# A change to a kernel

A Trainium2 kernel in raw Bass. Each change is traced through the code before it is run; then its result is given, and at the end why.

## The inputs

From the reference program:

~~~python
kernel_name = 'mk_recurrent_d1_jaxref_r8_2b962f'
~~~

The reference program's inputs, by name, type and shape:

~~~text
L0_attn_x: float32 [16, 256, 128]
L0_attn_wq: float32 [32, 4, 4]
L0_attn_wk: float32 [32, 4, 4]
L0_attn_wv: float32 [32, 4, 4]
L0_attn_wi: float32 [4, 384]
L0_attn_bi: float32 [4]
L0_attn_wf: float32 [4, 384]
L0_attn_bf: float32 [4]
L0_attn_ln_w: float32 [128]
L0_ffn_router_w: float32 [128, 8]
L0_ffn_router_b: float32 [8]
L0_ffn_w1: float32 [8, 128, 1024]
L0_ffn_b1: float32 [8, 1024]
L0_ffn_w2: float32 [8, 512, 128]
L0_ffn_b2: float32 [8, 128]
~~~

## The kernel

This version passes the check below. Parts that the changes do not touch are left out, as marked.

~~~python
import itertools
from contextlib import ExitStack
import concourse.bass as bass
from concourse import mybir
F32 = mybir.dt.float32
F32R = mybir.dt.float32r
BF16 = mybir.dt.bfloat16
I32 = mybir.dt.int32
ALU = mybir.AluOpType
ACT = mybir.ActivationFunctionType
AX = mybir.AxisListType
P = 128
def mlstm_moe_block(nc, x, wq, wk, wv, wi, bi, wf, bf, ln_w, router_w, router_b, w1, b1, w2, b2, out):
    B, S, D = x.shape
    NTOK = B * S
    T = NTOK // P
    NH = bi.shape[0]
    DH = D // NH
    DA = DH + 1
    E = w1.shape[0]
    H2 = w1.shape[2]
    HID = H2 // 2
    HC = HID // P
    R = B * NH
    NBLK = T + E - 1
    NX = 4
    CH = 3
    assert NBLK % CH == 0 and S == 2 * P and D == P and R == 64
    NCH = NBLK // CH
    XG = 8
    TG = T // XG
    NV = (T + 2) // 3
    DVE_VL = (3, 5, 7, 8, 10)
    GS = 8
    FORGET = 3
    PICK_BANK = (2, 3, 3, 4)
    PICK_COL = (0, 0, S, 0)
    NBS = B // 4
    RIGHTS = {0: ((1, 2), (1, 3))}
    RIGHTS.update({b: ((2 + (b - 1) // 4, (b - 1) % 4),) for b in range(1, 4 * (NBS - 2) + 1)})
    NEG = -1.0e30
    GROUPS = [(0, 4), (4, 4), (8, 4), (12, 4)]
    NPC = 8
    TP = T // NPC
    NSTEPS = 25
    SQUARES_AT = {1: (0, 1), 8: (2,), 9: (3,), 16: (4,), 17: (5,), 24: (6,), 25: (7,)}
    SCAT_AT = [0, 0] + [b for b in range(2, 14) for _ in range(2 if b in (2, 3, 4, 5, 7, 9) else 3)]
    assert len(SCAT_AT) == T
    GT = 8
    EPS_LN = 1e-5
    EPS_N = 1e-8
    NL = E + 2 * NH
    VL = D + NL
    BIG = 3.0e38
    xs_dram = nc.dram_tensor("xs_sorted", (NBLK * P, D), F32).ap()
    y_dram = nc.dram_tensor("y_tokens", (NTOK, D), F32).ap()
    nrow_dram = nc.dram_tensor("negated_rows", (E, H2), F32).ap()
    x_t = x.rearrange("b (k p) d -> p (b k) d", p=P)
    y_t = y_dram.rearrange("(b p k) d -> p b (k d)", p=P, k=2)
    x_pairs = x.rearrange("b (p k) d -> p b (k d)", k=2)
    out_t = out.rearrange("b (p k) d -> p b (k d)", k=2)
    ctx = ExitStack()
    with ctx:
        def sb(name, shape, dt=F32):
            return ctx.enter_context(nc.sbuf_tensor(name, shape, dt))
        def sem(name):
            return ctx.enter_context(nc.semaphore(name))
        x_sb = sb("x_sb", [P, T, D])
        xn = sb("xn", [P, T, D])
        xnT = sb("xnT", [P, NTOK])
        u_all = sb("u_all", [P, T, NH, DA])
        w1_sb = sb("w1_sb", [P, E, H2])
        yg = w1_sb[:, :, :].rearrange("p e h -> p (e h)")[:, 0:T * D].rearrange("p (t d) -> p t d", d=D)
        wc = sb("wc", [P, 3, H2])
        xsT = sb("xsT", [P, 2, D])
        w2_sb = sb("w2_sb", [P, E * HC * D])
        xs_sb = sb("xs_sb", [P, NX, CH, D])
        ident = sb("ident", [P, P])
        ident_bf = sb("ident_bf", [P, P], BF16)
        tril = sb("tril", [P, P], BF16)
        ones_bf = sb("ones_bf", [P, P], BF16)
        zeros = sb("zeros", [P, S])
# ... lines 83 to 96 left out
        NR = 64
# ... lines 98 to 125 left out
        idx = sb("idx", [P, NBLK], I32)
# ... lines 127 to 154 left out
        ys_sb = ffn[:, 0:2 * CH * D].rearrange("p (i n d) -> p i n d", i=2, n=CH)
        yb = ffn[:, 6 * D:8 * D].rearrange("p (i d) -> p i d", i=2)
        sy = ffn[:, 8 * D:10 * D].rearrange("p (i d) -> p i d", i=2)
# ... lines 158 to 162 left out
        head_bank = ctx.enter_context(nc.psum_tensor("head_bank", [P, NH, 512], F32))
        bank = [ctx.enter_context(nc.psum_tensor(f"bank{i}", [P, 512], F32)) for i in (0, 1, 6, 7)]
        bank[2:2] = [head_bank[:, h, :] for h in range(NH)]
        xT_bank = [bank[i] for i in (0, 1, 6, 7)]
        def rows_bank(j):
            return bank[4][:, 0:P] if j >= 2 else bank[7][:, (2 + j) * P:(3 + j) * P]
# ... lines 169 to 171 left out
        s_yb = sem("s_yb")
        s_xna = sem("s_xna")
        s_xnp = sem("s_xnp")
        s_zero = sem("s_zero")
# ... lines 176 to 194 left out
        s_scat = sem("s_scat")
        s_bexp = sem("s_bexp")
        s_wc = sem("s_wc")
# ... lines 198 to 200 left out
        s_sc = sem("s_sc")
# ... lines 202 to 209 left out
        s_uu = sem("s_uu")
        s_yp = sem("s_yp")
        s_ye = sem("s_ye")
        s_yst = [sem(f"s_yst{i}") for i in range(NX)]
        s_yg = [sem(f"s_yg{i}") for i in range(NPC)]
        s_norm = sem("s_norm")
        s_sy = sem("s_sy")
        s_id = sem("s_id")
        s_fina = sem("s_fina")
        s_sum = sem("s_sum")
        s_sq = sem("s_sq")
        s_prod = sem("s_prod")
        s_out = sem("s_out")
# ... lines 223 to 258 left out
        s_idx = sem("s_idx")
# ... lines 260 to 265 left out
        s_ind = sem("s_ind")
        s_tri = sem("s_tri")
        s_cnt0 = sem("s_cnt0")
        s_maskc = sem("s_maskc")
        s_lc = sem("s_lc")
        s_uones = sem("s_uones")
        s_xone = sem("s_xone")
        s_xr = sem("s_xr")
        s_gamma = sem("s_gamma")
        NSMALL = 7
        block = ctx.enter_context(nc.Block())
        @block.sync
        def _(sp):
            def pairs_of(rows, g):
                return rows[:, g * TP:(g + 1) * TP, :].rearrange("p (b k) d -> p b (k d)", k=2)
            for i in range(XG):
                sp.dma_start(x_sb[:, i * TG:(i + 1) * TG, :], x_t[:, i * TG:(i + 1) * TG, :]).then_inc(s_x[i], 16)
            sp.dma_start(last_rows, w1[:, D - 1, :]).then_inc(s_lr, 16)
            for e in range(E):
                sp.dma_start(w1_sb[:, e, :], w1[e]).then_inc(s_w1, 16)
            sp.wait_ge(s_neg, 1)
            sp.dma_start(nrow_dram, last_rows).then_inc(s_nr, 16)
            blank = b2_sb[:, :, :].rearrange("p e d -> p (e d)")
            rows_of_p = xs_dram.rearrange("(p n) d -> p (n d)", p=P)
            whole = NBLK * D // (E * D)
            sp.wait_ge(s_pz, 1)
            sp.dma_start(rows_of_p[:, 0:whole * E * D].rearrange("p (n c) -> p n c", n=whole),
                         blank.unsqueeze(1).to_broadcast([P, whole, E * D])).then_inc(s_fill, 16)
            sp.dma_start(rows_of_p[:, whole * E * D:NBLK * D], blank[:, 0:NBLK * D - whole * E * D]).then_inc(s_fill, 16)
            sp.wait_ge(s_w1, 16 * E)
            sp.dma_start(w1_sb[P - 1:P, :, :], b1.unsqueeze(0)).then_inc(s_b1, 16)
            sp.wait_ge(s_sc, 6)
            sp.dma_start(w2_sb[:, :].rearrange("p (e c d) -> p e c d", e=E, c=HC),
                         w2.rearrange("e (c p) d -> p e c d", p=P)).then_inc(s_w2, 16)
            sp.wait_ge(s_fill, 32)
            sp.dma_start(b2_sb[:, :, :], b2.partition_broadcast(P)).then_inc(s_w2, 16)
            sp.wait_ge(s_scat, 16 * T)
            for c in range(NCH):
                if c >= NX:
                    sp.wait_ge(s_xsp, (c - NX + 1) * CH)
                    sp.wait_ge(s_idx, c - NX + 1)
                sp.dma_start(xs_sb[:, c % NX, :, :],
                             xs_dram[c * CH * P:(c + 1) * CH * P, :].rearrange("(n p) d -> p n d", p=P)).then_inc(s_xs[c % NX], 16)
                if c == NX + 1:
                    sp.wait_ge(s_sc, B)
                    for g in range(NPC):
                        sp.dma_start(pairs_of(x_sb, g), x_pairs[:, g * TP // 2:(g + 1) * TP // 2, :]).then_inc(s_xr, 16)
            for i in range(NX):
                sp.wait_ge(s_yst[i], 16 * CH * len(range(i, NCH, NX)))
            for g in range(NPC):
                sp.dma_start(pairs_of(yg, g), y_t[:, g * TP // 2:(g + 1) * TP // 2, :]).then_inc(s_yg[g], 16)
            for g in range(NPC):
                sp.wait_ge(s_fina, g + 1)
                sp.dma_start(out_t[:, g * TP // 2:(g + 1) * TP // 2, :], pairs_of(yg, g)).then_inc(s_out, 16)
            sp.wait_ge(s_out, 16 * NPC)
        @block.gpsimd
        def _(pool):
            pool.memset(zeros[:, :], 0.0).then_inc(s_zero, 1)
            pool.memset(ident[:, :], 0.0).then_inc(s_const, 1)
            pool.memset(block4[:, :], 1.0).then_inc(s_const, 1)
            pool.memset(center[:, :, :], -1.0 / DH).then_inc(s_const, 1)
            pool.wait_ge(s_const, 3)
            pool.affine_select(out=ident[:, :], in_=ident[:, :], compare_op=ALU.not_equal, fill=1.0,
                               base=0, pattern=[[-1, P]], channel_multiplier=1).then_inc(s_const, 1)
            b4 = block4[:, :].rearrange("p (g o) -> p g o", o=4)
# ... lines 331 to 343 left out
            for n in (2, 0, 1):
                pool.tensor_tensor(natbd[:, n, :].rearrange("p (g i) -> p g i", i=4),
                                   block4[:, :].rearrange("p (g i) -> p g i", i=4),
                                   nat[:, n, :].unsqueeze(1).to_broadcast([P, P // 4, 4]), ALU.mult).then_inc(s_nat, 1)
            def normalised(g):
                pool.wait_ge(s_rsq, g + 1)
                for t in (GS * g + 3, GS * g + 6, GS * g + 7):
                    pool.tensor_scalar(xn[:, t, :], x_sb[:, t, :], rstd[:, t:t + 1], nmr[:, t:t + 1],
                                       ALU.mult, ALU.add).then_inc(s_xnp, 1)
            normalised(0)
            pool.wait_ge(s_pz, 2)
            for x in range(2):
                for n in range(3):
                    q0 = 12 * x + 4 * n
                    cells = pick[:, :, n, :].rearrange("p j (i q) -> p j i q", q=32)[:, :, :, q0:q0 + NH]
                    pool.tensor_copy(cells, ident[:, R * x:R * (x + 1)].rearrange("p (h j i) -> p j i h", h=NH, i=4)).then_inc(s_pick, 1)
            pool.memset(u_all[:, :, :, 0:1], 1.0).then_inc(s_uones, 1)
            pool.memset(triones[:, :], 1.0).then_inc(s_tri, 1)
            pool.memset(maskn[:, :, :], 0.0).then_inc(s_maskc, 1)
# ... lines 363 to 371 left out
            pool.iota(desc8[:, :], [[-1, E]], base=E, channel_multiplier=0,
                      allow_small_or_imprecise_dtypes=True).then_inc(s_cnt0, 1)
            pool.iota(blk_start[:, :], [[P, NBLK]], base=0, channel_multiplier=0,
                      allow_small_or_imprecise_dtypes=True).then_inc(s_cnt0, 1)
            pool.iota(blk_pos[:, :], [[P, NBLK]], base=0, channel_multiplier=1,
                      allow_small_or_imprecise_dtypes=True).then_inc(s_cnt0, 1)
            normalised(2)
            pool.wait_ge(s_maskc, 1)
            pool.affine_select(out=maskn[:, :, :], in_=maskn[:, :, :], compare_op=ALU.is_ge, fill=NEG,
                               base=0, pattern=[[0, NH], [1, P]], channel_multiplier=-1).then_inc(s_maskc, 1)
            pool.tensor_copy(ident_bf[:, :], ident[:, :]).then_inc(s_maskc, 1)
            normalised(3)
            pool.memset(xsT[:, :, :], 1.0).then_inc(s_xone, 1)
            pool.wait_ge(s_small, 16 * 4)
            pool.tensor_scalar(gamma[:, :], gamma[:, :], 1.0, None, ALU.add).then_inc(s_gamma, 1)
            last_of_head = gamma[:, :].rearrange("p (h d) -> p h d", h=NH)[:, :, DH - 1:DH]
            pool.wait_ge(s_gamma, 1)
            pool.tensor_scalar(last_of_head, last_of_head, -1.0, None, ALU.mult).then_inc(s_gamma, 1)
            pool.wait_ge(s_nr, 16)
            pool.wait_ge(s_w1, 16 * E)
# ... lines 392 to 394 left out
            pool.wait_ge(s_xT, T // 4)
            pool.iota(xn[:, :, D - 1:D].bitcast(I32), [[P, T], [0, 1]], base=0, channel_multiplier=1).then_inc(s_id, 1)
            pool.wait_ge(s_id, 1)
            pool.wait_ge(s_fill, 32)
            pool.wait_ge(s_pos, 1)
            for t in range(T):
                if SCAT_AT[t] != (SCAT_AT[t - 1] if t else 0):
                    pool.wait_ge(s_sc, SCAT_AT[t])
                pool.indirect_dma_start(xs_dram, bass.IndirectOffsetOnAxis(ap=pos[:, t:t + 1], axis=0),
                                        xn[:, t, :], None).then_inc(s_scat, 16)
            for j in range(NBLK):
                pool.wait_ge(s_ye, j + 1)
                pool.wait_ge(s_idx, j // CH + 1)
                pool.indirect_dma_start(y_dram, bass.IndirectOffsetOnAxis(ap=idx[:, j:j + 1], axis=0),
                    ys_sb[:, j // CH % 2, j % CH, :], None, bounds_check=NTOK - 1, oob_is_err=False).then_inc(s_yst[j // CH % NX], 16)
        @block.scalar
        def _(act):
            act.dma_start(nat[:, 2, :], wv.rearrange("h o i -> (h o) i")).then_inc(s_wsmall, 16)
            act.dma_start(gates_raw[0:NH, :], wf).then_inc(s_wsmall, 16)
            act.dma_start(gates_raw[NH:2 * NH, :], wi).then_inc(s_wsmall, 16)
            act.dma_start(wvl[:, D:D + E], router_w).then_inc(s_wsmall, 16)
            act.dma_start(nat[:, 0, :], wq.rearrange("h o i -> (h o) i")).then_inc(s_wsmall, 16)
            act.dma_start(nat[:, 1, :], wk.rearrange("h o i -> (h o) i")).then_inc(s_wsmall, 16)
            def rsqrt_start(g):
                gt = slice(GS * g, GS * (g + 1))
                act.wait_ge(s_var, g + 1)
                act.activation(ra[:, gt], veps[:, gt], ACT.Sqrt).then_inc(s_y0, 1)
            def normalised(g):
                act.wait_ge(s_rsq, g + 1)
                for t in (GS * g + 1, GS * g + 2, GS * g + 5):
                    act.activation(xn[:, t, :], x_sb[:, t, :], ACT.Identity, scale=rstd[:, t:t + 1],
                                   bias=nmr[:, t:t + 1]).then_inc(s_xna, 1)
            def xT_copy(q):
                act.wait_ge(s_xT, q + 1)
                act.activation(xnT[:, q * 512:(q + 1) * 512], xT_bank[q % 4][:, :], ACT.Copy).then_inc(s_xTe, 1)
            def evac_vl(c):
                n = min(3, T - 3 * c)
                act.wait_ge(s_vl, c + 1)
                src = bank[2 + c % 4][:, 0:n * VL].rearrange("p (t c) -> p t c", c=VL)
                act.activation(lgt[:, 3 * c:3 * c + n, :], src[:, :, D:VL], ACT.Copy)
                act.activation(u_all[:, 3 * c:3 * c + n, :, 1:DH],
                               src[:, :, 0:D].rearrange("p t (h d) -> p t h d", h=NH)[:, :, :, 0:DH - 1], ACT.Copy).then_inc(s_vla, 1)
            act.preload_act_table_set("sqrt_and_others")
            rsqrt_start(0)
# ... lines 439 to 442 left out
            act.wait_ge(s_wT, 1)
            act.activation(wvl[:, 0:D], bank[4][:, P:2 * P], ACT.Copy).then_inc(s_wts, 1)
            act.activation(wvl[:, D + E:VL], bank[4][:, 2 * P:2 * P + 2 * NH], ACT.Copy).then_inc(s_wts, 1)
            act.activation(wqk[:, :], bank[4][:, 0:P], ACT.Copy, scale=float(DH) ** -0.5).then_inc(s_wts, 1)
            rsqrt_start(1)
            xT_copy(0)
# ... lines 449 to 451 left out
            act.wait_ge(s_lr, 16)
            act.activation(last_rows, last_rows, ACT.Copy, scale=-1.0).then_inc(s_neg, 1)
            rsqrt_start(2)
            xT_copy(2)
# ... lines 456 to 469 left out
            def evac_q(c):
                act.wait_ge(s_q, c + 1)
                act.activation(q_all[:, c * 512:(c + 1) * 512], xT_bank[c % 4][:, :], ACT.Copy).then_inc(s_qe, 1)
            act.wait_ge(s_f, 1)
            act.activation(f_abs, f_tok, ACT.Abs).then_inc(s_e, 1)
# ... lines 475 to 480 left out
            act.wait_ge(s_gg2, 1)
            act.activation(gs[:, 0, :], bank[5][0:R, 0:S], ACT.Copy).then_inc(s_gs, 1)
            act.wait_ge(s_grest, 1)
            act.activation(gs[:, 1, :], grest, ACT.Copy).then_inc(s_gs, 1)
            evac_q(4)
            evac_q(5)
            def pick_copy(j, n):
                act.wait_ge(s_picked, j + 1)
                act.activation(sel[:, j:j + n, :].rearrange("p j s -> p (j s)"), bank[2 + j][:, 0:n * S], ACT.Copy).then_inc(s_sel, 1)
            def right_rows(j, h):
                act.activation(right[:, h, j, :], sel[:, j, :], ACT.Identity, scale=rmask[:, 0, h:h + 1],
                               bias=rmask[:, 1, h:h + 1]).then_inc(s_rt, 1)
# ... lines 493 to 498 left out
            act.wait_ge(s_picked, 3)
            act.activation(sel[:, 3, :], bank[4][:, 0:S], ACT.Copy).then_inc(s_seld, 1)
            act.wait_ge(s_sel, 2)
            def forget_row():
                act.wait_ge(s_fd, 1)
                act.activation(fdiff, fdiff, ACT.Exp).then_inc(s_flr, 1)
            def decay(b, m):
                act.wait_ge(s_ld, 3 * b + m + 1)
                if b >= 2:
                    act.wait_ge(s_cm, 2 * (b - 1))
                act.activation(dm[:, b % 2, :, m, :], bank[(3 * b + m) % 2][:, :].rearrange("p (h t) -> p h t", h=NH),
                               ACT.Exp).then_inc(s_dm, 1)
            def evac_u(b):
                act.wait_ge(s_ut, b + 1)
                if b >= 1:
                    act.wait_ge(s_o, b)
                act.activation(uTs[:, :], bank[6][:, 0:S], ACT.Copy).then_inc(s_ute, 1)
            def outputs(b):
                act.wait_ge(s_o, b + 1)
                if b == FORGET:
                    act.activation(tm[:, :, :], bank[7][:, 3 * P:3 * P + 2 * R].rearrange("p (k r) -> p k r", k=2), ACT.Copy).then_inc(s_tm, 1)
                act.activation(u_all[:, 2 * b:2 * b + 2, :, 0:DH],
                               bank[7][:, 0:2 * D].rearrange("p (k h d) -> p k h d", k=2, h=NH), ACT.Copy).then_inc(s_oe, 1)
            def copy_w(j):
                e = act.value_load(bexp_i[0:1, j:j + 1], min_val=0, max_val=E - 1)
                if j >= 3:
                    act.wait_ge(s_h, j - 2)
                act.activation(wc[:, j % 3, HID:H2], w1_sb[:, bass.ds(e, 1), HID:H2], ACT.Copy).then_inc(s_wc, 1)
            def evac_xs(j):
                act.wait_ge(s_xsp, j + 1)
                if j >= 2:
                    act.wait_ge(s_h, j - 1)
                act.activation(xsT[0:P - 1, j % 2, :], bank[4][0:P - 1, 0:P], ACT.Copy).then_inc(s_xse, 1)
            def first_xs():
                act.wait_ge(s_xone, 1)
                act.wait_ge(s_xsp, 2)
                act.activation(xsT[0:P - 1, :, :].rearrange("p j t -> p (j t)"), bank[7][0:P - 1, 2 * P:4 * P], ACT.Copy).then_inc(s_xse, 2)
            def squares(i):
                g, half = i // 2, i % 2
                b0, nb = GROUPS[g]
                t0 = half * GT // 2
                act.wait_ge(s_ut, B)
                act.wait_ge(s_lc, (b0 + nb) // 2)
                if g >= 2:
                    act.wait_ge(s_norm, NSTEPS * (g - 1))
                act.activation(sqs[g % 2][:, t0:t0 + GT // 2, :, :],
                               u_all[:, 2 * b0 + t0:2 * b0 + t0 + GT // 2, :, 1:DA], ACT.Square).then_inc(s_sq, 1)
            def gate(j):
                act.wait_ge(s_hg, j + 1)
                if j >= 2:
                    act.wait_ge(s_uu, j - 1)
                act.activation(sg[:, j % 2, :, :].rearrange("p c t -> p (c t)"), bank[2 * (j % 2) + 1][:, :],
                               ACT.Sigmoid).then_inc(s_th, 1)
            def sigmoid(j):
                act.wait_ge(s_yb, j + 1)
                if j >= 2:
                    act.wait_ge(s_ye, j - 1)
                act.activation(sy[:, j % 2, :], yb[:, j % 2, :], ACT.Sigmoid).then_inc(s_sy, 1)
            decay(0, 0)
            decay(0, 1)
# ... lines 559 to 602 left out
                    sigmoid(j - 2)
                if 1 <= j < NBLK:
                    gate(j)
                if j == 1:
                    outputs(B - 1)
                if j >= 2 and j != NBLK - 1:
                    sigmoid(j - 2)
                for i in SQUARES_AT.get(j, ()):
                    squares(i)
            for g in range(NPC):
                act.wait_ge(s_sum, g + 1)
                act.activation(yg[:, g * TP:(g + 1) * TP, :], bank[g][:, :].rearrange("p (t d) -> p t d", d=D), ACT.Copy).then_inc(s_fina, 1)
        @block.vector
        def _(dve):
            chain = [0]
            def link(ins, fill=None):
                chain[0] += 1
                ins.then_inc(s_chain, 1)
                if fill:
                    nxt = next(fill, None)
                    if nxt is not None:
                        chain[0] += 1
                        nxt.then_inc(s_chain, 1)
                dve.wait_ge(s_chain, chain[0])
            def rsqrt_steps(v, n):
                a, b, y, y2 = ra[:, 0:n], rb_[:, 0:n], ry[:, 0:n], ry2[:, 0:n]
                yield dve.tensor_scalar(a.bitcast(I32), v.bitcast(I32), 1, None, ALU.logical_shift_right)
                yield dve.tensor_scalar(y.bitcast(I32), a.bitcast(I32), -1.0, float(0x5F3759DF), ALU.mult, ALU.add)
                for _ in range(3):
                    yield dve.tensor_tensor(a, y, y, ALU.mult)
                    yield dve.scalar_tensor_tensor(b, a, -0.5, v, ALU.mult, ALU.mult)
                    yield dve.scalar_tensor_tensor(y2, b, 1.5, y, ALU.add, ALU.mult)
                    y, y2 = y2, y
                return y
            def stats_of(g, t0, t1):
                for t in range(GS * g + t0, GS * g + t1):
                    if t % TG == 0:
                        dve.wait_ge(s_x[t // TG], 16)
                    last = dve.bn_stats(stats[:, t, :], x_sb[:, t, :])
                return last
            def variance(g):
                gt = slice(GS * g, GS * (g + 1))
                for t in range(GS * g, GS * (g + 1)):
                    last = dve.bn_aggr(mv[:, t, :], stats[:, t, :])
                link(last)
                dve.tensor_scalar(veps[:, gt], mv[:, gt, 1], EPS_LN, None, ALU.add).then_inc(s_var, 1)
            def newton(g):
                gt = slice(GS * g, GS * (g + 1))
                dve.wait_ge(s_var, g + 1)
                dve.wait_ge(s_y0, g + 1)
                link(dve.reciprocal(ry[:, gt], ra[:, gt]))
                link(dve.tensor_tensor(rb_[:, gt], ry[:, gt], ry[:, gt], ALU.mult))
                link(dve.scalar_tensor_tensor(ry2[:, gt], rb_[:, gt], -0.5, veps[:, gt], ALU.mult, ALU.mult))
                link(dve.scalar_tensor_tensor(rstd[:, gt], ry2[:, gt], 1.5, ry[:, gt], ALU.add, ALU.mult))
                dve.scalar_tensor_tensor(nmr[:, gt], mv[:, gt, 0], -1.0, rstd[:, gt], ALU.mult, ALU.mult).then_inc(s_rsq, 1)
                dve.wait_ge(s_rsq, g + 1)
            def normalised(g):
                for t in (GS * g, GS * g + 4):
                    dve.tensor_scalar(xn[:, t, :], x_sb[:, t, :], rstd[:, t:t + 1], nmr[:, t:t + 1],
                                      ALU.mult, ALU.add).then_inc(s_xn, 1)
            def evac_vl(c):
                n = min(3, T - 3 * c)
                dve.wait_ge(s_vl, c + 1)
                src = bank[2 + c % 4][:, 0:n * VL].rearrange("p (t c) -> p t c", c=VL)
                dve.tensor_copy(lgt[:, 3 * c:3 * c + n, :], src[:, :, D:VL])
                dve.tensor_copy(u_all[:, 3 * c:3 * c + n, :, 1:DH],
                                src[:, :, 0:D].rearrange("p t (h d) -> p t h d", h=NH)[:, :, :, 0:DH - 1]).then_inc(s_vld, 1)
# ... lines 670 to 704 left out
            def route():
                yield dve.tensor_tensor(lg[:, :, :], lgt[:, :, 0:E], rb_sb[:, 0:E].unsqueeze(1).to_broadcast([P, T, E]), ALU.add)
                yield dve.tensor_reduce(rmax[:, :], lg[:, :, :], AX.X, ALU.max)
                yield dve.tensor_tensor(r1[:, :, :], lg[:, :, :], rmax[:, :].unsqueeze(2).to_broadcast([P, T, E]), ALU.is_equal)
                yield dve.tensor_tensor(lg[:, :, :], r1[:, :, :], desc8[:, :].unsqueeze(1).to_broadcast([P, T, E]), ALU.mult)
                yield dve.tensor_reduce(rmax[:, :], lg[:, :, :], AX.X, ALU.max)
# ... lines 711 to 763 left out
            def positions():
                dve.tensor_tensor(pos3[:, :, :], rank.rearrange("p (e t) -> p e t", e=E),
                                  edelta[:, :].unsqueeze(2).to_broadcast([P, E, T]), ALU.add).then_inc(s_rank, 1)
                dve.wait_ge(s_rank, 1)
                yield dve.tensor_tensor(pos3[:, :, :], pos3[:, :, :], oh[:, :, :], ALU.mult)
                yield dve.tensor_reduce(posf[:, :], pos3[:, :, :].rearrange("p e t -> p t e"), AX.X, ALU.add)
                dve.tensor_copy(pos[:, :], posf[:, :]).then_inc(s_pos, 1)
# ... lines 771 to 782 left out
            def copy_w(j):
                e = dve.value_load(bexp_i[0:1, j:j + 1], min_val=0, max_val=E - 1)
                if j >= 3:
                    dve.wait_ge(s_h, j - 2)
                dve.tensor_copy(wc[:, j % 3, 0:HID], w1_sb[:, bass.ds(e, 1), 0:HID]).then_inc(s_wv, 1)
            def weigh(b):
                dve.wait_ge(s_sc, b + 1)
                if b >= 2:
                    dve.wait_ge(s_ut, b - 1)
                for m0, m1 in ((0, 2), (2, 3)):
                    dve.wait_ge(s_dm, 3 * b + m1)
                    dve.tensor_tensor(cm[:, b % 2, :, m0:m1, :], dm[:, b % 2, :, m0:m1, :],
                                      head_bank[:, :, m0 * P:m1 * P].rearrange("p h (m t) -> p h m t", t=P), ALU.mult).then_inc(s_cm, 1)
            def left_rows(b):
                if b >= 4:
                    dve.wait_ge(s_ld, 3 * (b - 3))
                dve.tensor_scalar(left[:, b % 4, :], sel[:, b // 4, :], lmask[:, 0, b % 4:b % 4 + 1],
                                  lmask[:, 1, b % 4:b % 4 + 1], ALU.mult, ALU.add).then_inc(s_lf, 1)
            def last_columns(b):
                dve.wait_ge(s_oe, b + 2)
                rows = u_all[:, 2 * b:2 * b + 4, :, :]
                dve.tensor_reduce(rows[:, :, :, DH], rows[:, :, :, 1:DH], AX.X, ALU.add).then_inc(s_lc, 1)
# ... lines 805 to 830 left out
            def normalise(g):
# ... lines 832 to 848 left out
                yield dve.tensor_tensor(ssum[:, 0:n], ssum[:, 0:n], rden[:, 0:n], ALU.mult)
                yield dve.tensor_scalar(veps[:, 0:n], ssum[:, 0:n], EPS_LN, None, ALU.add)
                y = yield from rsqrt_steps(veps[:, 0:n], n)
                yield dve.tensor_tensor(coef[:, 0:n], y, rden[:, 0:n], ALU.mult)
                for a, b in halves:
                    yield dve.tensor_tensor(sq[:, a:b, :, :], uv[:, a:b, :, :],
                                            coef[:, a * NH:b * NH].rearrange("p (t h) -> p t h", h=NH).unsqueeze(3).to_broadcast([P, b - a, NH, DH]),
                                            ALU.mult)
                dve.wait_ge(s_gamma, 2)
                for a, b in halves:
                    last = dve.tensor_tensor(uv[:, a:b, :, :], sq[:, a:b, :, :],
                                             gamma[:, :].rearrange("p (h d) -> p h d", h=NH).unsqueeze(1).to_broadcast([P, b - a, NH, DH]),
                                             ALU.mult)
                    yield last
            def normalise_all(groups):
                for g in groups:
                    yield from normalise(g)
            def step(steps, count=1):
                for _ in range(count):
                    dve.wait_ge(s_norm, norms[0])
                    ins = next(steps, None)
                    if ins is None:
                        return False
                    norms[0] += 1
                    ins.then_inc(s_norm, 1)
                return True
            norms = [0]
            def finish():
                for g in range(NPC):
                    ts = slice(g * TP, (g + 1) * TP)
                    y = yg[:, ts, :]
                    hd = "p t (h d) -> p t h d"
                    dve.wait_ge(s_yg[g], 16)
                    dve.wait_ge(s_norm, NSTEPS * len(GROUPS))
                    dve.tensor_tensor(y.rearrange(hd, h=NH), y.rearrange(hd, h=NH), u_all[:, ts, :, 1:DA],
                                      ALU.mult).then_inc(s_prod, 1)
            def product(j):
                dve.wait_ge(s_th, j + 1)
                dve.wait_ge(s_h, j + 1)
                if j >= 2:
                    dve.wait_ge(s_yp, j - 1)
                flat = "p c t -> p (c t)"
                dve.tensor_tensor(uT[:, j % 2, :, :].rearrange(flat), bank[2 * (j % 2)][:, :], sg[:, j % 2, :, :].rearrange(flat),
                                  ALU.mult).then_inc(s_uu, 1)
            def add_bias(j):
                e = dve.value_load(bexp_i[0:1, j:j + 1], min_val=0, max_val=E - 1)
                dve.wait_ge(s_yp, j + 1)
                if j >= 2:
                    dve.wait_ge(s_ye, j - 1)
                dve.tensor_tensor(yb[:, j % 2, :].unsqueeze(1), bank[6 + j % 2][:, 0:D].unsqueeze(1), b2_sb[:, bass.ds(e, 1), :], ALU.add).then_inc(s_yb, 1)
            def silu(j):
                dve.wait_ge(s_yb, j + 1)
                dve.wait_ge(s_sy, j + 1)
                c = j // CH - 2
                if c >= 0 and j % CH == 0:
                    dve.wait_ge(s_yst[c % NX], 16 * CH * (c // NX + 1))
                dve.tensor_tensor(ys_sb[:, (j // CH) % 2, j % CH, :], sy[:, j % 2, :], yb[:, j % 2, :], ALU.mult).then_inc(s_ye, 1)
            def token_index(c):
                dve.wait_ge(s_xs[c % NX], 16 * (c // NX + 1))
                dve.tensor_tensor(idx[:, CH * c:CH * (c + 1)], xs_sb[:, c % NX, :, D - 1].bitcast(I32), past_i[:, CH * c:CH * (c + 1)],
                                  ALU.bitwise_or).then_inc(s_idx, 1)
            attention()
            dve.wait_ge(s_w2, 32)
            normals = normalise_all(range(len(GROUPS)))
            for j in range(NBLK + 2):
                if 1 <= j < NBLK - 1:
                    if j >= 2:
                        copy_w(j + 1)
                        step(normals)
                if j >= NBLK - 1:
                    silu(j - 2)
                if 1 <= j < NBLK:
                    product(j)
                    if j == 1:
                        last_columns(B - 2)
                    else:
                        step(normals)
                if j % CH == 1 and j < NBLK:
                    token_index(j // CH)
                if 1 <= j <= NBLK:
                    add_bias(j - 1)
                if 2 <= j < NBLK - 1:
                    silu(j - 2)
                    step(normals)
            while step(normals):
                pass
            finish()
        @block.tensor
        def _(pe):
            def keep_warm(n, b):
                for _ in range(n):
                    pe.matmul(bank[b][:, 0:S], zeros[:, 0:P], zeros[:, :], start=True, stop=True)
            def transposes(q):
                if q >= 4:
                    pe.wait_ge(s_xTe, q - 3)
                if q in (2, 4):
                    keep_warm(1, (0, 1, 6, 7)[q % 4])
                pe.wait_ge(s_xn, q + 1)
                pe.wait_ge(s_xna, 3 * (q // 2) + (3 if q % 2 else 2))
                pe.wait_ge(s_xnp, 3 * (q // 2) + (3 if q % 2 else 1))
                for i in range(4):
                    last = pe.transpose(xT_bank[q % 4][:, i * P:(i + 1) * P], xn[:, 4 * q + i, :], ident[:, :])
                last.then_inc(s_xT, 1)
            def vl_free(c):
                if c in DVE_VL:
                    pe.wait_ge(s_vld, DVE_VL.index(c) + 1)
                else:
                    pe.wait_ge(s_vla, c - len([i for i in DVE_VL if i < c]) + 1)
            def values(q):
                pe.wait_ge(s_xTe, q + 1)
                for t in range(4 * q, 4 * q + 4):
                    c = t // 3
                    if t % 3 == 0 and c >= 4:
                        vl_free(c - 4)
                    last = pe.matmul(bank[2 + c % 4][:, t % 3 * VL:(t % 3 + 1) * VL], xnT[:, t * P:(t + 1) * P], wvl[:, :],
                                     start=True, stop=True)
                    if t % 3 == 2 or t == T - 1:
                        last.then_inc(s_vl, 1)
            pe.wait_ge(s_zero, 1)
            keep_warm(12, 7)
            pe.wait_ge(s_wsmall, 16 * 6)
# ... lines 970 to 973 left out
            for n in range(3):
                last = pe.matmul(bank[4][:, 2 * P:2 * P + 2 * NH], gates_raw[:, n * D:(n + 1) * D], ident[0:2 * NH, 0:2 * NH],
                                 start=(n == 0), stop=(n == 2))
            last.then_inc(s_wT, 1)
            keep_warm(2, 7)
            transposes(0)
# ... lines 980 to 986 left out
            def queries(c):
                if c >= 4:
                    pe.wait_ge(s_qe, c - 3)
                else:
                    pe.wait_ge(s_xTe, T // 4)
                pe.matmul(xT_bank[c % 4][:, :], wqk[:, :], xnT[:, c * 512:(c + 1) * 512], start=True, stop=True).then_inc(s_q, 1)
            for c in range(4):
                queries(c)
# ... lines 995 to 1022 left out
            pe.matmul(bank[7][:, 0:E * T], ones_bf[:, :], ohc[:, 0:E * T], start=False, stop=True)
            pe.matmul(bank[7][:, E * T:E * T + E + 1], ones_bf[:, :], ohc[:, 0:E * T + 1:T], start=True, stop=True).then_inc(s_cnt, 1)
            queries(6)
            def rowsT(j):
                if j % CH == 0:
                    pe.wait_ge(s_xs[j // CH % NX], 16 * (j // CH // NX + 1))
                if j >= 3:
                    pe.wait_ge(s_xse, j)
                pe.transpose(rows_bank(j), xs_sb[:, j // CH % NX, j % CH, 0:D], ident[:, :]).then_inc(s_xsp, 1)
            def log_decay(b, m):
                n = 3 * b + m
# ... lines 1034 to 1049 left out
                pe.matmul(bank[n % 2][:, :], left[:, b % 4, s0:s0 + P], right[:, :, j, t0:t0 + P],
                          start=(m == 1), stop=True).then_inc(s_ld, 1)
            def scores(b):
                pe.wait_ge(s_qe, b // 2 + 1)
                if b >= 1:
                    pe.wait_ge(s_cm, 2 * b)
                for k in range(2):
                    for h in range(NH):
                        hs = slice(h * DH, (h + 1) * DH)
                        last = pe.matmul(head_bank[:, h, 2 * k * P:(2 + k) * P], xnT[hs, b * S + k * P:b * S + (k + 1) * P],
                                         q_all[hs, b * S + k * P:(b + 1) * S], start=True, stop=True)
                last.then_inc(s_sc, 1)
            def values_sum(b):
                if b >= 1:
                    pe.wait_ge(s_ute, b)
                else:
                    pe.wait_ge(s_qe, 7)
                for k in range(2):
                    pe.wait_ge(s_cm, 2 * b + k + 1)
                    for h in range(NH):
                        last = pe.matmul(bank[6][h * DH:(h + 1) * DH, k * P:S], u_all[:, 2 * b + k, h, 0:DH],
                                         cm[:, b % 2, h, 2 * k:2 + k, :].rearrange("p m t -> p (m t)"),
                                         start=(k == 0), stop=(k == 1))
                last.then_inc(s_ut, 1)
            def token_rows(b):
                pe.wait_ge(s_ute, b + 1)
# ... lines 1076 to 1083 left out
                for k in range(2):
                    last = pe.transpose(bank[7][:, k * P:(k + 1) * P], uTs[:, k:S:2], ident[:, :])
                last.then_inc(s_o, 1)
            def hidden(j):
                pe.wait_ge(s_xse, j + 1)
                pe.wait_ge(s_wc, j + 1)
                if j >= 2:
                    pe.wait_ge(s_uu, j - 1)
                for k, done in ((1, s_hg), (0, s_h)):
                    if k == 0:
                        pe.wait_ge(s_wv, j + 1)
                    for c in range(HC):
                        m = (k * HC + c) * P
                        last = pe.matmul(bank[2 * (j % 2) + k][:, c * P:(c + 1) * P], wc[:, j % 3, m:m + P],
                                         xsT[:, j % 2, :], start=True, stop=True)
                    last.then_inc(done, 1)
            def down(j, e):
                pe.wait_ge(s_uu, j + 1)
                if j >= 2:
                    pe.wait_ge(s_yb, j - 1)
                for c in range(HC):
                    last = pe.matmul(bank[6 + j % 2][:, 0:D], uT[:, j % 2, c, :], w2_sb[:, bass.ds(e * (HC * D) + c * D, D)],
                                     start=(c == 0), stop=(c == HC - 1))
                last.then_inc(s_yp, 1)
            pe.wait_ge(s_maskc, 3)
            pe.wait_ge(s_uones, 1)
# ... lines 1110 to 1149 left out
                if j < NBLK:
                    hidden(j)
                if j == 1:
                    token_rows(B - 1)
                    pe.wait_ge(s_ute, B)
                if j == 2:
                    pe.wait_ge(s_oe, B)
                if j >= 1:
                    down(j - 1, pe.value_load(bexp_i[0:1, j - 1:j], min_val=0, max_val=E - 1))
            pe.wait_ge(s_uu, NBLK)
            pe.wait_ge(s_xr, 16 * NPC)
            pe.wait_ge(s_yb, NBLK)
            for g in range(NPC):
                pe.matmul(bank[g][:, :], ident[:, :], x_sb[:, g * TP:(g + 1) * TP, :], start=True, stop=False)
            for g in range(NPC):
                pe.wait_ge(s_prod, g + 1)
                pe.matmul(bank[g][:, :], ident[:, :], yg[:, g * TP:(g + 1) * TP, :], start=False, stop=True).then_inc(s_sum, 1)
_INS = ["L0_attn_x", "L0_attn_wq", "L0_attn_wk", "L0_attn_wv", "L0_attn_wi", "L0_attn_bi", "L0_attn_wf", "L0_attn_bf",
        "L0_attn_ln_w", "L0_ffn_router_w", "L0_ffn_router_b", "L0_ffn_w1", "L0_ffn_b1", "L0_ffn_w2", "L0_ffn_b2"]
def kernel(**inputs):
    import numpy as _np
    import concourse.bacc as _bacc
    from concourse import mybir as _mybir
    from concourse.bass_utils import run_bass_kernel_spmd as _run
    nc = _bacc.Bacc("TRN2", target_bir_lowering=False, num_devices=1)
    arrays, args = {}, []
    for name in _INS:
        a = _np.ascontiguousarray(inputs[name])
        arrays[f"in_{name}"] = a
        args.append(nc.dram_tensor(f"in_{name}", a.shape, _mybir.dt.from_np(a.dtype), kind="ExternalInput").ap())
    shape = tuple(inputs["L0_attn_x"].shape)
    out = nc.dram_tensor("out_x", shape, _mybir.dt.float32, kind="ExternalOutput").ap()
    mlstm_moe_block(nc, *args, out)
    r = _run(nc, [arrays], core_ids=[0])
    return r.results[0]["out_x"]
~~~

## The check

Each version is built for the chip and then run in the instruction-level simulator with its race detector on. The run must end, and the outputs must be finite and agree with the reference within bounds. A version can fail by a data race, a semaphore race, a deadlock, NaN or inf, wrong values, a read of memory that it has not written, or a refusal by the build. The simulator fills memory that was never written with NaN and refuses most reads of bytes that still belong to an earlier tile. The race detector takes semaphore waits and drains, with what follows from them, as order. Queue order serves between TensorE's matmuls and transposes, except in the row-tile case below; on another engine it does not order a compute instruction's write after an earlier compute instruction's read, whatever the distance. It also counts as data races, when nothing orders them, two engines on one PSUM bank and 32-partition quadrant, reads included; two matmuls from different row tiles of one tiling mode into one bank and quadrant; and two Pool instructions in which different Q7 cores both read or both write the same 16 partitions, the cores being counted from each operand's start partition. A wait on an engine's compute instruction covers its earlier compute instructions. Most reads of SBUF or PSUM bytes last written under another tensor's name are refused, padding included.

## Change 1, to the kernel above

~~~diff
--- before.py
+++ after.py
@@ -43,7 +43,19 @@
     NPC = 8
     TP = T // NPC
     NSTEPS = 25
-    SQUARES_AT = {1: (0, 1), 8: (2,), 9: (3,), 16: (4,), 17: (5,), 24: (6,), 25: (7,)}
+    SQUARES_AT = {1: (0, 1), 7: (2,), 8: (3,), 12: (4,), 13: (5,), 18: (6,), 19: (7,)}
+    LATE = 9
+    JL = NBLK - LATE
+    CL = JL // CH
+    SOLO = 34
+    PRODUCTS_AT = {33: (0, 1, 2), 34: (3, 4), 35: (5, 6), 36: (7,)}
+    ADDS_AT = {34: (1,), 35: (3,), 36: (5, 6), 37: (7,)}
+    POOL_ADDS = (0, 2, 4)
+    JOINS_AT = {37: (0, 1), 38: (2,), 39: (3, 4), 40: (5, 6, 7, 8)}
+    TOKENS_AT = {CH * c + 1: (c,) for c in range(CL - 1)}
+    TOKENS_AT.update({26: (9, 10), 27: (11,), 28: (12,)})
+    GATHERS_AT = {27: (0,), 28: (1,), 29: (2, 3, 4)}
+    assert JL % CH == 0
     SCAT_AT = [0, 0] + [b for b in range(2, 14) for _ in range(2 if b in (2, 3, 4, 5, 7, 9) else 3)]
     assert len(SCAT_AT) == T
     GT = 8
@@ -54,6 +66,9 @@
     BIG = 3.0e38
     xs_dram = nc.dram_tensor("xs_sorted", (NBLK * P, D), F32).ap()
     y_dram = nc.dram_tensor("y_tokens", (NTOK, D), F32).ap()
+    sx_dram = nc.dram_tensor("s_and_x", (NTOK, 2 * D), F32).ap()
+    sx_t = sx_dram.rearrange("(b p k) c -> b p k c", p=P, k=2)
+    out_rows = out.rearrange("b s d -> (b s) d")
     nrow_dram = nc.dram_tensor("negated_rows", (E, H2), F32).ap()
     x_t = x.rearrange("b (k p) d -> p (b k) d", p=P)
     y_t = y_dram.rearrange("(b p k) d -> p b (k d)", p=P, k=2)
@@ -70,7 +85,10 @@
         xnT = sb("xnT", [P, NTOK])
         u_all = sb("u_all", [P, T, NH, DA])
         w1_sb = sb("w1_sb", [P, E, H2])
-        yg = w1_sb[:, :, :].rearrange("p e h -> p (e h)")[:, 0:T * D].rearrange("p (t d) -> p t d", d=D)
+        yg = xnT[:, :].rearrange("p (t d) -> p t d", d=D)
+        u_flat = u_all[:, :, :, :].rearrange("p t h c -> p (t h c)")
+        gx = u_flat[:, 0:LATE * 2 * D].rearrange("p (i c) -> p i c", c=2 * D)
+        lz = u_flat[:, LATE * 2 * D:LATE * 3 * D].rearrange("p (i d) -> p i d", d=D)
         wc = sb("wc", [P, 3, H2])
         xsT = sb("xsT", [P, 2, D])
         w2_sb = sb("w2_sb", [P, E * HC * D])
@@ -272,6 +290,13 @@
         s_xone = sem("s_xone")
         s_xr = sem("s_xr")
         s_gamma = sem("s_gamma")
+        s_yz = sem("s_yz")
+        s_sx = sem("s_sx")
+        s_gx = sem("s_gx")
+        s_late = sem("s_late")
+        s_finv = sem("s_finv")
+        s_finp = sem("s_finp")
+        s_fin = sem("s_fin")
         NSMALL = 7
         block = ctx.enter_context(nc.Block())
         @block.sync
@@ -299,6 +324,15 @@
                          w2.rearrange("e (c p) d -> p e c d", p=P)).then_inc(s_w2, 16)
             sp.wait_ge(s_fill, 32)
             sp.dma_start(b2_sb[:, :, :], b2.partition_broadcast(P)).then_inc(s_w2, 16)
+            sp.wait_ge(s_zero, 1)
+            sp.wait_ge(s_sc, 9)
+            sp.dma_start(y_dram.rearrange("(p n) d -> p (n d)", p=P).rearrange("p (m c) -> p m c", c=S),
+                         zeros[:, :].unsqueeze(1).to_broadcast([P, T * D // S, S])).then_inc(s_yz, 16)
+            def s_rows(g):
+                sp.wait_ge(s_norm, NSTEPS * (g + 1))
+                b0, nb = GROUPS[g]
+                for b in range(b0, b0 + nb):
+                    sp.dma_start(sx_t[b][:, :, 0:D], xn[:, 2 * b:2 * b + 2, :]).then_inc(s_sx, 16)
             sp.wait_ge(s_scat, 16 * T)
             for c in range(NCH):
                 if c >= NX:
@@ -310,14 +344,24 @@
                     sp.wait_ge(s_sc, B)
                     for g in range(NPC):
                         sp.dma_start(pairs_of(x_sb, g), x_pairs[:, g * TP // 2:(g + 1) * TP // 2, :]).then_inc(s_xr, 16)
+                if c == NX + 3:
+                    sp.wait_ge(s_xr, 16 * NPC)
+                    for b in range(B):
+                        sp.dma_start(sx_t[b][:, :, D:2 * D], x_sb[:, 2 * b:2 * b + 2, :]).then_inc(s_sx, 16)
+                if c in (6, 8, 10, 12):
+                    s_rows((c - 6) // 2)
             for i in range(NX):
-                sp.wait_ge(s_yst[i], 16 * CH * len(range(i, NCH, NX)))
+                sp.wait_ge(s_yst[i], 16 * CH * len(range(i, CL, NX)))
             for g in range(NPC):
                 sp.dma_start(pairs_of(yg, g), y_t[:, g * TP // 2:(g + 1) * TP // 2, :]).then_inc(s_yg[g], 16)
             for g in range(NPC):
-                sp.wait_ge(s_fina, g + 1)
+                if g in POOL_ADDS:
+                    sp.wait_ge(s_finp, POOL_ADDS.index(g) + 1)
+                else:
+                    sp.wait_ge(s_finv, g + 1 - len([i for i in POOL_ADDS if i < g]))
                 sp.dma_start(out_t[:, g * TP // 2:(g + 1) * TP // 2, :], pairs_of(yg, g)).then_inc(s_out, 16)
             sp.wait_ge(s_out, 16 * NPC)
+            sp.wait_ge(s_fin, 16 * LATE)
         @block.gpsimd
         def _(pool):
             pool.memset(zeros[:, :], 0.0).then_inc(s_zero, 1)
@@ -402,11 +446,40 @@
                     pool.wait_ge(s_sc, SCAT_AT[t])
                 pool.indirect_dma_start(xs_dram, bass.IndirectOffsetOnAxis(ap=pos[:, t:t + 1], axis=0),
                                         xn[:, t, :], None).then_inc(s_scat, 16)
-            for j in range(NBLK):
+            def gather(i):
+                pool.wait_ge(s_idx, (JL + i) // CH + 1)
+                pool.indirect_dma_start(gx[:, i, :], None, sx_dram, bass.IndirectOffsetOnAxis(ap=idx[:, JL + i:JL + i + 1], axis=0),
+                    bounds_check=NTOK - 1, oob_is_err=False).then_inc(s_gx, 16)
+            def add_x(g):
+                ts = slice(g * TP, (g + 1) * TP)
+                pool.wait_ge(s_xr, 16 * NPC)
+                pool.wait_ge(s_prod, g + 1)
+                pool.tensor_tensor(yg[:, ts, :], yg[:, ts, :], x_sb[:, ts, :], ALU.add).then_inc(s_finp, 1)
+            pool.drain()
+            pool.wait_ge(s_yz, 16)
+            for j in range(JL):
+                if j in (6, 12, 18, 24):
+                    pool.drain()
                 pool.wait_ge(s_ye, j + 1)
                 pool.wait_ge(s_idx, j // CH + 1)
                 pool.indirect_dma_start(y_dram, bass.IndirectOffsetOnAxis(ap=idx[:, j:j + 1], axis=0),
                     ys_sb[:, j // CH % 2, j % CH, :], None, bounds_check=NTOK - 1, oob_is_err=False).then_inc(s_yst[j // CH % NX], 16)
+                for i in GATHERS_AT.get(j, ()):
+                    pool.wait_ge(s_norm, NSTEPS * len(GROUPS))
+                    pool.wait_ge(s_sx, 16 * 2 * B)
+                    gather(i)
+            add_x(0)
+            gather(5)
+            add_x(2)
+            gather(6)
+            add_x(4)
+            gather(7)
+            gather(8)
+            pool.wait_ge(s_out, 16 * NPC)
+            for i in range(LATE):
+                pool.wait_ge(s_late, i + 1)
+                pool.indirect_dma_start(out_rows, bass.IndirectOffsetOnAxis(ap=idx[:, JL + i:JL + i + 1], axis=0),
+                    lz[:, i, :], None, bounds_check=NTOK - 1, oob_is_err=False).then_inc(s_fin, 16)
         @block.scalar
         def _(act):
             act.dma_start(nat[:, 2, :], wv.rearrange("h o i -> (h o) i")).then_inc(s_wsmall, 16)
@@ -523,7 +596,8 @@
                 e = act.value_load(bexp_i[0:1, j:j + 1], min_val=0, max_val=E - 1)
                 if j >= 3:
                     act.wait_ge(s_h, j - 2)
-                act.activation(wc[:, j % 3, HID:H2], w1_sb[:, bass.ds(e, 1), HID:H2], ACT.Copy).then_inc(s_wc, 1)
+                h0 = 0 if j >= SOLO else HID
+                act.activation(wc[:, j % 3, h0:H2], w1_sb[:, bass.ds(e, 1), h0:H2], ACT.Copy).then_inc(s_wc, 1)
             def evac_xs(j):
                 act.wait_ge(s_xsp, j + 1)
                 if j >= 2:
@@ -609,9 +683,6 @@
                     sigmoid(j - 2)
                 for i in SQUARES_AT.get(j, ()):
                     squares(i)
-            for g in range(NPC):
-                act.wait_ge(s_sum, g + 1)
-                act.activation(yg[:, g * TP:(g + 1) * TP, :], bank[g][:, :].rearrange("p (t d) -> p t d", d=D), ACT.Copy).then_inc(s_fina, 1)
         @block.vector
         def _(dve):
             chain = [0]
@@ -855,8 +926,9 @@
                                             coef[:, a * NH:b * NH].rearrange("p (t h) -> p t h", h=NH).unsqueeze(3).to_broadcast([P, b - a, NH, DH]),
                                             ALU.mult)
                 dve.wait_ge(s_gamma, 2)
+                dve.wait_ge(s_scat, 16 * T)
                 for a, b in halves:
-                    last = dve.tensor_tensor(uv[:, a:b, :, :], sq[:, a:b, :, :],
+                    last = dve.tensor_tensor(xn[:, 2 * b0 + a:2 * b0 + b, :].rearrange("p t (h d) -> p t h d", h=NH), sq[:, a:b, :, :],
                                              gamma[:, :].rearrange("p (h d) -> p h d", h=NH).unsqueeze(1).to_broadcast([P, b - a, NH, DH]),
                                              ALU.mult)
                     yield last
@@ -873,15 +945,21 @@
                     ins.then_inc(s_norm, 1)
                 return True
             norms = [0]
-            def finish():
-                for g in range(NPC):
-                    ts = slice(g * TP, (g + 1) * TP)
-                    y = yg[:, ts, :]
-                    hd = "p t (h d) -> p t h d"
-                    dve.wait_ge(s_yg[g], 16)
-                    dve.wait_ge(s_norm, NSTEPS * len(GROUPS))
-                    dve.tensor_tensor(y.rearrange(hd, h=NH), y.rearrange(hd, h=NH), u_all[:, ts, :, 1:DA],
-                                      ALU.mult).then_inc(s_prod, 1)
+            def piece_product(g):
+                ts = slice(g * TP, (g + 1) * TP)
+                dve.wait_ge(s_yg[g], 16)
+                dve.wait_ge(s_norm, NSTEPS * len(GROUPS))
+                dve.tensor_tensor(yg[:, ts, :], yg[:, ts, :], xn[:, ts, :], ALU.mult).then_inc(s_prod, 1)
+            def piece_add(g):
+                ts = slice(g * TP, (g + 1) * TP)
+                dve.wait_ge(s_xr, 16 * NPC)
+                dve.wait_ge(s_prod, g + 1)
+                dve.tensor_tensor(yg[:, ts, :], yg[:, ts, :], x_sb[:, ts, :], ALU.add).then_inc(s_finv, 1)
+            def join(i):
+                dve.wait_ge(s_gx, 16 * (i + 1))
+                dve.wait_ge(s_ye, JL + i + 1)
+                link(dve.tensor_tensor(lz[:, i, :], lz[:, i, :], gx[:, i, 0:D], ALU.mult))
+                dve.tensor_tensor(lz[:, i, :], lz[:, i, :], gx[:, i, D:2 * D], ALU.add).then_inc(s_late, 1)
             def product(j):
                 dve.wait_ge(s_th, j + 1)
                 dve.wait_ge(s_h, j + 1)
@@ -900,9 +978,12 @@
                 dve.wait_ge(s_yb, j + 1)
                 dve.wait_ge(s_sy, j + 1)
                 c = j // CH - 2
-                if c >= 0 and j % CH == 0:
+                if c >= 0 and j % CH == 0 and j < JL:
                     dve.wait_ge(s_yst[c % NX], 16 * CH * (c // NX + 1))
-                dve.tensor_tensor(ys_sb[:, (j // CH) % 2, j % CH, :], sy[:, j % 2, :], yb[:, j % 2, :], ALU.mult).then_inc(s_ye, 1)
+                if j == JL:
+                    dve.wait_ge(s_norm, NSTEPS * len(GROUPS))
+                gated = ys_sb[:, (j // CH) % 2, j % CH, :] if j < JL else lz[:, j - JL, :]
+                dve.tensor_tensor(gated, sy[:, j % 2, :], yb[:, j % 2, :], ALU.mult).then_inc(s_ye, 1)
             def token_index(c):
                 dve.wait_ge(s_xs[c % NX], 16 * (c // NX + 1))
                 dve.tensor_tensor(idx[:, CH * c:CH * (c + 1)], xs_sb[:, c % NX, :, D - 1].bitcast(I32), past_i[:, CH * c:CH * (c + 1)],
@@ -911,10 +992,10 @@
             dve.wait_ge(s_w2, 32)
             normals = normalise_all(range(len(GROUPS)))
             for j in range(NBLK + 2):
-                if 1 <= j < NBLK - 1:
-                    if j >= 2:
+                if 2 <= j < NBLK - 1:
+                    if j + 1 < SOLO:
                         copy_w(j + 1)
-                        step(normals)
+                    step(normals)
                 if j >= NBLK - 1:
                     silu(j - 2)
                 if 1 <= j < NBLK:
@@ -922,17 +1003,20 @@
                     if j == 1:
                         last_columns(B - 2)
                     else:
-                        step(normals)
-                if j % CH == 1 and j < NBLK:
-                    token_index(j // CH)
+                        step(normals, 2)
+                for c in TOKENS_AT.get(j, ()):
+                    token_index(c)
                 if 1 <= j <= NBLK:
                     add_bias(j - 1)
                 if 2 <= j < NBLK - 1:
                     silu(j - 2)
                     step(normals)
-            while step(normals):
-                pass
-            finish()
+                for g in PRODUCTS_AT.get(j, ()):
+                    piece_product(g)
+                for g in ADDS_AT.get(j, ()):
+                    piece_add(g)
+                for i in JOINS_AT.get(j, ()):
+                    join(i)
         @block.tensor
         def _(pe):
             def keep_warm(n, b):
@@ -1090,7 +1174,7 @@
                 if j >= 2:
                     pe.wait_ge(s_uu, j - 1)
                 for k, done in ((1, s_hg), (0, s_h)):
-                    if k == 0:
+                    if k == 0 and j < SOLO:
                         pe.wait_ge(s_wv, j + 1)
                     for c in range(HC):
                         m = (k * HC + c) * P
@@ -1156,14 +1240,6 @@
                     pe.wait_ge(s_oe, B)
                 if j >= 1:
                     down(j - 1, pe.value_load(bexp_i[0:1, j - 1:j], min_val=0, max_val=E - 1))
-            pe.wait_ge(s_uu, NBLK)
-            pe.wait_ge(s_xr, 16 * NPC)
-            pe.wait_ge(s_yb, NBLK)
-            for g in range(NPC):
-                pe.matmul(bank[g][:, :], ident[:, :], x_sb[:, g * TP:(g + 1) * TP, :], start=True, stop=False)
-            for g in range(NPC):
-                pe.wait_ge(s_prod, g + 1)
-                pe.matmul(bank[g][:, :], ident[:, :], yg[:, g * TP:(g + 1) * TP, :], start=False, stop=True).then_inc(s_sum, 1)
 _INS = ["L0_attn_x", "L0_attn_wq", "L0_attn_wk", "L0_attn_wv", "L0_attn_wi", "L0_attn_bi", "L0_attn_wf", "L0_attn_bf",
         "L0_attn_ln_w", "L0_ffn_router_w", "L0_ffn_router_b", "L0_ffn_w1", "L0_ffn_b1", "L0_ffn_w2", "L0_ffn_b2"]
 def kernel(**inputs):
~~~

### Trace

1. The hunks in order:
 - Constants: SQUARES_AT moves. LATE, JL, CL, SOLO and the schedule tables are new.
 - DRAM: `sx_dram` and its views, and `out_rows`.
 - Views: `yg` moves from w1_sb to xnT; `gx` and `lz` lie on u_all.
 - Semaphores: s_yz, s_sx, s_gx, s_late, s_finv, s_finp, s_fin.
 - SP: zero fill of y_dram, sx stores, new final waits.
 - Pool: scatters stop at JL; gathers, adds, drains and late scatters are added.
 - ACT: `copy_w` takes the whole row from SOLO; the final copies go.
 - DVE: normalise writes xn; products, adds and joins replace `finish`; steps and token_index are rescheduled.
 - PE: no s_wv wait from SOLO; the final matmuls go.

2. Sizes. R=64 and NH=4 give B=16, T=32, NTOK=4096. E=8 (the name desc8 and the divisibility assert agree) gives NBLK=39, NCH=13, JL=30, CL=10. u_all has 32·4·33=4224 words per partition; gx takes 0:2304 and lz 2304:3456, so both fit. yg takes all 4096 words of xnT. The views keep the tensor's own name, so no foreign-name read arises. No SBUF is added.

3. Does normalise finish before `dve.wait_ge(s_norm, NSTEPS * len(GROUPS))` on its own queue? The step calls are one at the head, two after product and one after silu, so four per j from j=2. Step 100 falls at j=26 (25 trips). `silu(30)` runs at j=32, with the count already 100. Removing the `while` loop leaves nothing undone.

4. Do squares arrive in time? Group 1 starts at step 26, in j=8 after product(8). ACT issues squares(2) at j=7 and squares(3) at j=8, after gate(8) and sigmoid(6); these need product(6), add_bias(6) and silu(4), all earlier DVE work. Group 2 starts at step 51 in j=14 with squares at 12 and 13, which need s_norm 25, met at j=8. Group 3 starts at step 76 in j=20 with squares at 18 and 19, which need 50, met at j=14. No cycle. Part of normalise is left out; its yield count is unchanged.

5. Does writing xn race the scatters that read it? `dve.wait_ge(s_scat, 16 * T)` covers all 32. Pool waited on s_xT before those scatters, which covers PE's transposes. Row 2·b0+a in pair order agrees with `uTs[:, k:S:2]` and with sx_t's (b p k), so the values line up. The name b0 inside normalise lies in left-out lines.

6. Can SP block the loads? After load 6 it waits for s_norm 25 (DVE j=8) with blocks through 20 loaded. After load 8 it waits for 50 (j=14), after load 10 for 75 (j=20), after load 12 for 100 (j=26). At c=7 it waits only for loads it issued at c=5. Load 12 needs s_idx 9 (token_index(8), j=25) and s_xsp 27. Token_index(10) at j=26 needs load 10, which needs s_idx 7 from j=19. Token_index(12) at j=28 needs rowsT(26), already behind product(28). All satisfiable.

7. y_dram rows that belong to late blocks are no longer scattered; are they unwritten when `y_t` is loaded? The fill writes 16·256 words on each of 128 partitions, the whole tensor. Pool waits for s_yz before any scatter, and SP reads after s_yst, so the fill reaches SP through Pool. The counts for chunks 0–9 over four semaphores are 3,3,2,2, as `range(i, CL, NX)` gives.

8. sx and gathers. s_sx receives 16 x stores and 16 s stores: 32·16=512, equal to `16 * 2 * B`. The first gather, after Pool j=27, waits for this total and for s_norm 100, so u_all's readers (DVE, ACT through s_sq, PE through s_ut) are finished. Gather(0) needs s_idx 11 (j=26), gather(3) needs 12, gather(6) needs 13 (j=28). A skipped out-of-range row leaves old u_all words: evacuated outputs, last columns, all written and finite. Its result is skipped again on the scatter to out.

9. Late path. silu(30..38) writes lz[0..8]; the first is behind the s_norm wait. join(8) at j=40 follows silu(38) at the head of that trip and waits for s_ye 39. `link` orders the multiply before the add. s_late reaches 9.

10. Can `dve.wait_ge(s_gx, 16 * (i + 1))` be met by mixed gathers? Nine Pool DMAs share s_gx and may overlap. The Trainium skill's DMA page says that two DMAs in flight on one semaphore can satisfy an intermediate multiple early, and queue order is not completion order. On a chip, a join could in principle pass on pieces of two gathers. No line waits on gather i before issuing gather i+1. The starting version has `pool.wait_ge(s_small, 16 * 4)` with NSMALL=7, but that issue code is left out, so it does not settle the question. For size: gather(0) is issued by Pool j=27, whereas its join sits at DVE j=37; gathers 7 and 8 are close together, and join(7) may come near both. This stays open as a possible semaphore race.

11. Products and output. piece_product(0) at j=33 waits for s_yg[0]; SP gets there after scatter 29, whose silu was at j=31. Pool adds 0,2,4 wait for s_prod 1,3,5. DVE adds run 1,3,5,6,7; SP waits for s_finv 1,2,3,4,5 in that order. xnT's PE readers ended in attention, before s_scat completed and long before the yg load. Pool waits for all of s_out before writing out_rows, so late rows overwrite the provisional ones in order. SP ends on s_fin 144=16·9.

12. Weight copies. DVE copies through block 33, and PE waits on s_wv only for j<34. ACT copies columns 0:1024 from block 34 after s_h j−2, which covers PE's read of the slot and, through PE, DVE's older write. w1_sb is no longer overwritten by yg, so these late reads are intact. The waits in the removed PE and ACT tails guarded only work that is also removed.

13. Pool's added tensor_tensor has all operands in SBUF starting at partition 0, so each core touches its own partitions. The drains only delay; nothing they wait for depends on a later Pool instruction.

14. Weighing: buffers, counts and schedules close. The riskiest new access is the gather over u_all, closed by the s_norm 100 wait. The remaining doubt is the shared s_gx with partial waits, which would be a semaphore race if same-queue DMAs are taken as unordered. The forecast is a pass with that reservation.

Verdict before the run: it passes the check (chance of passing: 71 in 100).

### Result

The version failed with a semaphore race.

~~~text
SemaphoreRace: DVE (I-4342) waits for semaphore $228 s_gx >= 48, which can be met by Pool (I-553) (incremented it to 48) and also by Pool (I-590) (incremented it to 144): on hardware the wait may pass after either.
~~~

## Trying a fix

Step 10 found this. In `join(2)` DVE waits for `s_gx >= 48`; Pool's I-553 makes 48 and Pool's I-590 makes 144, that of `gather(8)`. Every join shares the partial wait. The full 144 proves that every gather landed, so each join must wait for it.

~~~diff
--- before.py
+++ after.py
@@ -957,5 +957,5 @@
                 dve.tensor_tensor(yg[:, ts, :], yg[:, ts, :], x_sb[:, ts, :], ALU.add).then_inc(s_finv, 1)
             def join(i):
-                dve.wait_ge(s_gx, 16 * (i + 1))
+                dve.wait_ge(s_gx, 16 * LATE)
                 dve.wait_ge(s_ye, JL + i + 1)
                 link(dve.tensor_tensor(lz[:, i, :], lz[:, i, :], gx[:, i, 0:D], ALU.mult))
~~~

All nine gathers are counted, so no uncounted increment can meet a join's wait. Pool reaches `gather(8)` after `add_x(4)`, which needs s_prod 5 from trip 34; the first join is in trip 37, and no gather waits for a join, so no cycle arises. Early joins now wait for the last gather, which gives up some overlap. No semaphore or space is added. The remaining risk is a later fault, in the final scatters or left-out lines. Chance of passing: 86 in 100.

The patched version passed the check.

The run confirms that the full total, 144, ends the message; nothing was run on a chip. The fault is closed with more order than needed: joins 0 to 7 now wait for `gather(8)`. "Every join shares the partial wait" is false: `16 * (i + 1)` is already 144 for `join(8)`. "each join must wait for it" is too strong: one semaphore per gather, awaited at 16, would also identify each gather.

## Why change 1 failed

The deciding rule is on the Trainium skill's DMA page: a DMA's sixteen shares finish independently, so a partial total over several DMAs in flight does not show that a given one has landed. Before the change there was no `s_gx`, and each final load of `yg` had its own `s_yg[g]`. A chip is exposed too: the page reports stale partitions on trn2 from such sharing, so `join` could multiply by old `gx` words.

The trace in hindsight. Step 10 met the fault and did not act on it. It recorded that "No line waits on gather i before issuing gather i+1" and cited the right rule, yet left the matter "open as a possible semaphore race". It weighed distance instead: "gather(0) is issued by Pool j=27, whereas its join sits at DVE j=37". Trip distance is time, not order.

The printed code sufficed: no wait in Pool's gather sequence depends on a join, so nothing holds a later gather behind an earlier join's wait.

Step 14 then treated the point as a reservation and called the gather over u_all the riskiest access. That write is ordered by the `s_norm` 100 wait. One clause of step 11 does not hold: xnT's readers need not end "before s_scat completed", because the last entry of `SCAT_AT` is 13 and `scores(13)` to `scores(15)` may follow the last scatter. SP's `sp.wait_ge(s_sc, B)` does put them before the yg load. The patched version leaves that order as it was.

To carry over. When a change puts several DMAs on one semaphore, check each wait below the final total: unless what the engine waited for earlier already shows the counted DMAs landed, or the increments it does not count are ordered after that wait, or after the increments it counts, it does not identify which DMA has landed. A semaphore for each DMA, or a wait for the full total, does.
